# A change to a kernel

A Trainium2 kernel in Tile for eight cores. Each change is traced through the code before it is run; then its result is given, and at the end why.

## The inputs

From the reference program:

~~~python
kernel_name = 'mk_vit_tower_d1_tok_img1024_r4_b8f14a'
~~~

The reference program's inputs, by name, type and shape, before any split over the cores:

~~~text
x: bfloat16 [64, 3, 64, 64]
L0_tok_W: bfloat16 [256, 768]
L0_tok_b: bfloat16 [256]
L0_tok_pos_emb: bfloat16 [16, 256]
L0_attn_W_DQ: bfloat16 [128, 16]
L0_attn_W_UQ: bfloat16 [16, 128]
L0_attn_W_DKV: bfloat16 [256, 16]
L0_attn_W_UKV: bfloat16 [32, 256]
L0_attn_W_QR: bfloat16 [64, 16]
L0_attn_W_KR: bfloat16 [64, 16]
L0_attn_W_O: bfloat16 [16, 16]
L0_attn_q_norm_w: bfloat16 [16]
L0_attn_k_norm_w: bfloat16 [16]
L0_ffn_W1: bfloat16 [4, 256, 1024]
L0_ffn_b1: bfloat16 [4, 1024]
L0_ffn_W2: bfloat16 [4, 1024, 256]
L0_ffn_b2: bfloat16 [4, 256]
L0_ffn_Wu: bfloat16 [256, 1]
L0_ffn_bu: bfloat16 [1]
~~~

## The kernel

This version passes the check below.

~~~python
import concourse.bass as bass
import concourse.tile as tile
from concourse import mybir
BF = mybir.dt.bfloat16
F32 = mybir.dt.float32
I32 = mybir.dt.int32
ALU = mybir.AluOpType
ACTF = mybir.ActivationFunctionType
AX = mybir.AxisListType
ET = mybir.EngineType
GROUPS = [list(range(8))]
P = 128
EPS_LN = 1e-05
EPS_RMS = 1.1920929e-07
def input_shard_spec():
    return {"x": (("core_a", "core_b", "hbm"), None, None, None)}
def bc(ap, axis, n):
    shape = list(ap.shape)
    shape[axis] = n
    return ap.broadcast_to(shape)
def kernel(tc, ins, outs):
    nc = tc.nc
    out = outs[0]
    ins = {k: v.ap() if hasattr(v, "ap") else v for k, v in ins.items()}
    V, S, G, T = nc.vector, nc.scalar, nc.gpsimd, nc.tensor
    with (
        tc.sbuf_pool(name="cst", bufs=1) as cst,
        tc.sbuf_pool(name="wk", bufs=1) as wk,
        tc.psum_pool(name="ps", bufs=1) as ps,
    ):
        def sb(name, shape, dt=BF):
            return cst.tile(shape, dt, name=name)
        def bank(name, tag, dt=F32):
            return ps.tile([P, 512 if dt == F32 else 1024], dt, name=name, tag=tag)
        every = sb("every", [P, 8, 256])
        osb = sb("osb", [P, 256])
        with tc.manual_schedule(engines={ET.PE, ET.DVE, ET.Activation, ET.Pool, ET.SP}):
            S.preload_act_table_set("natural_log_exp_and_others")
            D = nc.sync
            tw = sb("tw", [P, 2, 768])
            xs = sb("xs", [96, 16, 4, 16])
            twv = ins["L0_tok_W"].rearrange("(t p) f -> p t f", p=P)
            D.dma_start(out=tw[:, :, 0:256], in_=twv[:, :, 0:256])
            S.dma_start(
                out=xs[:].rearrange("p i n j -> p (i n j)"),
                in_=ins["x"].rearrange("b c (n i) w -> (b c n) (i w)", i=16),
            )
            D.dma_start(out=tw[:, :, 256:768], in_=twv[:, :, 256:768])
            dkv = sb("dkv", [P, 2, 16])
            S.dma_start(out=dkv[:], in_=ins["L0_attn_W_DKV"].rearrange("(t p) d -> p t d", p=P))
            dq = sb("dq", [P, 16])
            D.dma_start(out=dq[:], in_=ins["L0_attn_W_DQ"])
            posb = sb("posb", [17, 256])
            S.dma_start(out=posb[0:16, :], in_=ins["L0_tok_pos_emb"])
            D.dma_start(out=posb[16:17, :], in_=ins["L0_tok_b"].rearrange("(o f) -> o f", o=1))
            kr = sb("kr", [64, 16])
            D.dma_start(out=kr[:], in_=ins["L0_attn_W_KR"])
            qr = sb("qr", [64, 16])
            D.dma_start(out=qr[:], in_=ins["L0_attn_W_QR"])
            posc = sb("posc", [P, 256])
            pmb = sb("pmb", [P, 1])
            ji = sb("ji", [P, P], I32)
            G.iota(ji[:], pattern=[[1, P]], base=0, channel_multiplier=0)
            pi = sb("pi", [P, 1], I32)
            G.iota(pi[:], pattern=[[0, 1]], base=0, channel_multiplier=1)
            ti = sb("ti", [P, 4], I32)
            G.iota(ti[:], pattern=[[1, 4]], base=128, channel_multiplier=-1)
            G.memset(posc[:], 0.0)
            G.memset(pmb[:], 0.0)
            uq = sb("uq", [16, 128])
            G.dma_start(out=uq[:], in_=ins["L0_attn_W_UQ"])
            ukv = sb("ukv", [32, 256])
            G.dma_start(out=ukv[:], in_=ins["L0_attn_W_UKV"])
            qw = sb("qw", [P, 16])
            G.dma_start(out=qw[:], in_=bc(ins["L0_attn_q_norm_w"].rearrange("(o f) -> o f", o=1), 0, P))
            kw = sb("kw", [P, 16])
            G.dma_start(out=kw[:], in_=bc(ins["L0_attn_k_norm_w"].rearrange("(o f) -> o f", o=1), 0, P))
            wo = sb("wo", [16, 16])
            G.dma_start(out=wo[:], in_=ins["L0_attn_W_O"])
            w1 = [sb(f"w1_{e}", [P, 2, 1024]) for e in range(4)]
            w2 = [sb(f"w2_{e}", [P, 8, 256]) for e in range(4)]
            G.memset(w1[0][:, 0, 0:1], 0.0)
            b1r = sb("b1r", [32, 128])
            G.dma_start(out=b1r[:], in_=ins["L0_ffn_b1"].rearrange("e (t f) -> (e t) f", f=128))
            wu = sb("wu", [P, 2, 1])
            G.dma_start(out=wu[:], in_=ins["L0_ffn_Wu"].rearrange("(t p) o -> p t o", p=P))
            bu = sb("bu", [P, 1])
            G.dma_start(out=bu[:], in_=bc(ins["L0_ffn_bu"].rearrange("(o f) -> o f", o=1), 0, P))
            b2 = sb("b2", [4, 256])
            G.dma_start(out=b2[:], in_=ins["L0_ffn_b2"])
            nbu = wk.tile([P, 1], F32, name="nbu")
            G.tensor_scalar(nbu[:], bu[:], -1.0, 0.0, ALU.mult, ALU.add)
            def load1(e):
                D.dma_start(out=w1[e][:], in_=ins["L0_ffn_W1"][e].rearrange("(t p) f -> p t f", p=P))
            def load2(e):
                D.dma_start(out=w2[e][:], in_=ins["L0_ffn_W2"][e].rearrange("(t p) d -> p t d", p=P))
            load1(0), load1(1), load2(0), load1(2), load2(1), load1(3), load2(2), load2(3)
            zw = sb("zw", [P, 512])
            V.memset(zw[:], 0.0)
            cen = sb("cen", [P, 2, 256])
            V.memset(cen[:], -1.0 / 256)
            tiny = sb("tiny", [P, P])
            V.memset(tiny[:], 16 * 2.0 ** -23 / 256)
            ones = sb("ones", [P, 1])
            V.memset(ones[:], 1.0 / 256)
            sel = sb("sel", [P, 8, 16])
            V.memset(sel[:], 1.0)
            pif = sb("pif", [P, 1], F32)
            V.tensor_copy(pif[:], pi[:])
            ident = sb("ident", [P, P])
            V.tensor_scalar(ident[:], ji[:], pif[:], None, ALU.is_equal)
            for t in range(2):
                V.tensor_add(cen[:, t, t * P:(t + 1) * P], cen[:, t, t * P:(t + 1) * P], ident[:])
            pd = sb("pd", [P, 2], I32)
            V.tensor_scalar(pd[:, 0:1], pi[:], 4, None, ALU.arith_shift_right)
            V.tensor_scalar(pd[:, 1:2], pi[:], 15, None, ALU.bitwise_and)
            jd = sb("jd", [P, P], I32)
            V.tensor_scalar(jd[:], ji[:], 4, None, ALU.arith_shift_right)
            pdf = sb("pdf", [P, 2], F32)
            V.tensor_copy(pdf[:], pd[:])
            V.tensor_copy(sel[0:16], bc(ident[0:16, 0:16].unsqueeze(1), 1, 8))
            bd = sb("bd", [P, P])
            V.tensor_scalar(bd[:], jd[:], pdf[:, 0:1], None, ALU.is_equal)
            bdv = bd[:].rearrange("p (h q) -> p h q", h=8)
            flat = lambda a: a.rearrange("p a b -> p (a b)")
            warm = [0]
            def dummy(n, cols=512, tag="H"):
                if n:
                    wt = bank(f"warm{warm[0]}", tag)
                    warm[0] += 1
                    for _ in range(n):
                        T.matmul(wt[:, 0:cols], lhsT=zw[:, 0:128], rhs=zw[:, 0:cols], start=True, stop=True)
            def dfill(ns, tag):
                dummy(max(1, int(ns * 1.95) // 192), 192, tag)
            def tr(dst, src, k):
                T.transpose(dst, src, ident[0:k, 0:k])
            def mm(dst, l, r, start=True, stop=True):
                T.matmul(dst, lhsT=l, rhs=r, start=start, stop=stop, skip_group_check=True)
            dq_r = sb("dq_r", [P, 8, 16])
            dkv_r = sb("dkv_r", [P, 2, 8, 16])
            kr_r = sb("kr_r", [P, 8, 16])
            qrw = sb("qrw", [P, 16])
            V.memset(kr_r[64:128], 0.0)
            V.memset(qrw[64:128], 0.0)
            dummy(4)
            twT = [sb(f"twT{c}", [P, 2, 256]) for c in range(3)]
            twTf = [flat(t[:]) for t in twT]
            def prep_w(c, b=None, ihs=(0, 1)):
                b = b or bank(f"pcw{c}", "ABC"[c])
                for ih in ihs:
                    f0 = (c * 2 + ih) * 128
                    for t in range(2):
                        mm(b[:, ih * 256:(ih + 1) * 256], tw[:, t, f0:f0 + 128], cen[:, t, :], t == 0, t == 1)
                return b
            pcw = [prep_w(0)]
            S.copy(twTf[0], pcw[0][:])
            xs2 = [sb(f"xs2_{ih}", [96, 4, 8, 16]) for ih in range(2)]
            xT = [sb(f"xT{ih}", [P, 3, 128]) for ih in range(2)]
            px = []
            for ih in range(2):
                V.tensor_copy(xs2[ih][:].rearrange("p n i j -> p i n j"), xs[:, ih * 8:(ih + 1) * 8])
            for ih in range(2):
                px.append(bank(f"px{ih}", "DE"[ih], BF))
                pxv = px[ih][:, 0:384].rearrange("p (c j b n) -> p j b c n", c=3, j=4, b=8)
                for nj in range(4):
                    tr(pxv[:, nj], xs2[ih][:, nj].rearrange("p i j -> p (i j)"), 96)
            pcw.append(prep_w(1))
            pxo = [px[ih][:, 0:384].rearrange("p (c j m) -> p c m j", c=3, j=4) for ih in range(2)]
            V.tensor_copy(xT[0][:].rearrange("p c (m j) -> p c m j", j=4), pxo[0])
            S.copy(xT[1][:].rearrange("p c (m j) -> p c m j", j=4), pxo[1])
            pw = bank("pw", "H", BF)
            tr(pw[:, 0:16], uq[:], 16)
            tr(pw[:, 16:48], ukv[:, 0:128], 32)
            tr(pw[:, 48:80], ukv[:, 128:256], 32)
            pcw.append(prep_w(2, None, (0,)))
            pcw2b = prep_w(2, bank("pcw2b", "F"), (1,))
            wT = sb("wT", [P, 96])
            S.copy(wT[:, 0:80], pw[:, 0:80])
            uqT = wT[:, 0:16]
            ukvT = wT[:, 16:80].rearrange("p (t m) -> p t m", t=2)
            woT = wT[0:16, 80:96]
            S.copy(twTf[1], pcw[1][:])
            V.tensor_copy(dq_r[:], bc(dq[:].unsqueeze(1), 1, 8))
            V.tensor_copy(dkv_r[:], bc(dkv[:].unsqueeze(2), 2, 8))
            pst = sb("pst", [17, 6], F32)
            V.bn_stats(pst[:], posb[:])
            V.tensor_scalar(kr_r[0:64], bc(kr[:].unsqueeze(1), 1, 8), 2.0 ** -9.5, None, ALU.mult)
            pmv = sb("pmv", [17, 2], F32)
            V.bn_aggr(pmv[:], pst[:])
            V.tensor_mul(qrw[0:64], qr[:], qw[0:64, :])
            V.tensor_scalar(posc[0:17], posb[:], pmv[:, 0:1], None, ALU.subtract)
            qk4 = sb("qk4", [P, 16])
            V.scalar_tensor_tensor(qk4[:], qw[:], 4.0, kw[:], ALU.mult, ALU.mult)
            V.tensor_copy(twTf[2][:, 0:256], pcw[2][:, 0:256])
            S.copy(twTf[2][:, 256:512], pcw2b[:, 256:512])
            pb = bank("pb", "D")
            mm(pb[:, 0:16], flat(dq_r[:]), uqT)
            for t in range(2):
                mm(pb[:, 16:32], flat(dkv_r[:, t]), ukvT[:, t, 0:16], t == 0, t == 1)
            mm(pb[:, 32:48], flat(kr_r[:]), qrw[:])
            hcT = wk.tile([P, 2, P], BF, name="hcT")
            selv = flat(sel[:])
            hb = [bank(f"hc{g}", "AG"[g]) for g in range(2)]
            def conv(c, g):
                for ih in range(2):
                    mm(hb[g][:, 0:128], twT[c][:, ih, g * P:(g + 1) * P], xT[ih][:, c], c == 0 and ih == 0, c == 2 and ih == 1)
            conv(0, 0), conv(0, 1), conv(1, 0), conv(1, 1)
            for g in range(2):
                mm(hb[g][:, 0:128], posc[:, g * P:(g + 1) * P], selv, False, False)
            conv(2, 0), conv(2, 1)
            pr = sb("pr", [P, 5, 16])
            V.tensor_copy(flat(pr[:, 0:3]), pb[:, 0:48])
            V.tensor_mul(pr[:, 3], pb[:, 16:32], qk4[:])
            abd = sb("abd", [P, 5, 8, 16])
            V.tensor_tensor(
                abd[:, 0:4], bc(pr[:, 0:4].unsqueeze(2), 2, 8), bc(bdv.unsqueeze(1), 1, 4), ALU.mult
            )
            A = [flat(abd[:, i]) for i in range(5)]
            V.tensor_copy(hcT[:, 0], hb[0][:, 0:128])
            S.copy(hcT[:, 1], hb[1][:, 0:128])
            pa = bank("pa", "E")
            for t in range(2):
                mm(pa[0:16, 0:128], ukvT[:, t, 16:32], flat(dkv_r[:, t]), t == 0, t == 1)
            av_r = sb("av_r", [16, 128])
            S.mul(av_r[:], pa[0:16, 0:128], 2.0 ** -9.5)
            pwo = bank("pwo", "H", BF)
            tr(pwo[0:16, 0:16], wo[:], 16)
            S.copy(wT[0:16, 80:96], pwo[0:16, 0:16])
            V.tensor_copy(pmb[0:17], pmv[:, 0:1])
            sqh = wk.tile([P, 2, P], BF, name="sqh")
            sqs = wk.tile([P, P], BF, name="sqs")
            pqk, sq, ss, rs = [], [], [], []
            for g in range(2):
                b = bank(f"pqk{g}", "FB"[g])
                for i, a in enumerate((0, 1, 3)):
                    mm(b[:, i * 128:(i + 1) * 128], A[a], hcT[:, g], i == 0, i == 2)
                pqk.append(b)
                V.tensor_mul(sqh[:, g], hcT[:, g], hcT[:, g])
                sq.append(wk.tile([P, 256], BF, name=f"sq{g}"))
            for g in range(2):
                S.activation(sq[g][:], pqk[g][:, 0:256], ACTF.Square)
            pH = [bank(f"pH{g}", "HG"[g]) for g in range(2)]
            def embed(g):
                d = pH[g][:, 0:128]
                mm(d, selv, posc[:, g * P:(g + 1) * P], True, False)
                for c in range(3):
                    for ih in range(2):
                        mm(d, xT[ih][:, c], twT[c][:, ih, g * P:(g + 1) * P], False, False)
            def fill(ns):
                cols = int(ns * 1.95)
                while cols > 0:
                    c = min(cols, 192)
                    mm(pH[0][:, 512 - c:512], zw[:, 0:128], zw[:, 0:c], False, False)
                    cols -= c
            V.tensor_add(sqs[:], sqh[:, 0], sqh[:, 1])
            mm(pb[:, 48:64], av_r[:], woT)
            def var_part(g):
                b = bank(f"ss{g}", "CA"[g])
                n = 3 - g
                mm(
                    b[:, 0:n * 128].rearrange("p (a t) -> p a t", a=n), tiny[:],
                    bc(sqs[:].unsqueeze(1), 1, n), True, False,
                )
                ss.append(b)
            embed(0)
            var_part(0)
            mm(ss[0][:, 0:256], bd[:], sq[0][:], False, True)
            var_part(1)
            mm(ss[1][:, 0:256], bd[:], sq[1][:], False, True)
            embed(1)
            fill(200)
            wb = bank("wb", "E")
            for kt_ in range(6):
                for t in range(2):
                    mm(wb[:, kt_:kt_ + 1], tw[:, t, kt_ * 128:(kt_ + 1) * 128], ones[:, 0:1], t == 0, t == 1)
            V.tensor_copy(pr[:, 4], pb[:, 48:64])
            V.tensor_mul(abd[:, 4], bc(pr[:, 4].unsqueeze(1), 1, 8), bdv)
            mneg = sb("mneg", [P, 16])
            V.tensor_scalar(mneg[:], ji[:, 0:16], pdf[:, 1:2], -1e30, ALU.is_gt, ALU.mult)
            nident = sb("nident", [P, P])
            V.tensor_scalar(nident[:], ident[:], -1.0, None, ALU.mult)
            tm = sb("tm", [P, 4], I32)
            V.tensor_scalar(tm[:], ti[:], 3, None, ALU.bitwise_and)
            thr4 = sb("thr4", [P, 4], F32)
            V.tensor_scalar(thr4[:], tm[:], 0.25, None, ALU.mult)
            inv = sb("inv", [P, 4], F32)
            V.tensor_scalar(inv[:], tm[:], 1.0, None, ALU.add)
            V.reciprocal(inv[:], inv[:])
            pw2 = bank("pw2", "D", BF)
            tr(pw2[:, 0:32], b1r[:], 32)
            wbs = sb("wbs", [P, 6])
            b1T = sb("b1T", [P, 32], F32)
            for g in range(2):
                n = (3 - g) * 128
                l = wk.tile([P, n], F32, name=f"lns{g}")
                r = wk.tile([P, n], BF, name=f"rs{g}")
                S.activation(l[:], ss[g][:, 0:n], ACTF.Ln, bias=16 * EPS_RMS * EPS_LN)
                S.activation(r[:], l[:], ACTF.Exp, scale=-0.5)
                rs.append(r)
            rr = rs[0][:, 256:384]
            qk = [wk.tile([P, 2, P], BF, name=f"qk{g}") for g in range(2)]
            qe = [wk.tile([P, 8, 8, 16], BF, name=f"qe{g}") for g in range(2)]
            zr = wk.tile([P, 2, P], BF, name="zr")
            kt = [wk.tile([P, P], BF, name=f"kt{g}") for g in range(2)]
            vv = [wk.tile([P, 8, 16], BF, name=f"vv{g}") for g in range(2)]
            def scale_qk(g):
                V.tensor_mul(
                    qk[g][:], pqk[g][:, 0:384].rearrange("p (a t) -> p a t", a=3)[:, 0:3:2],
                    rs[g][:, 0:256].rearrange("p (a t) -> p a t", a=2),
                )
            def expand_q(g):
                V.tensor_tensor(
                    qe[g][:], bc(qk[g][:, 0].rearrange("p (b q) -> p b q", b=8).unsqueeze(2), 2, 8),
                    bc(bdv.unsqueeze(1), 1, 8), ALU.mult,
                )
            scale_qk(0)
            V.tensor_mul(zr[:], hcT[:], bc(rr.unsqueeze(1), 1, 2))
            S.copy(wbs[:], wb[:, 0:6])
            S.copy(b1T[:], pw2[:, 0:32])
            expand_q(0)
            scale_qk(1)
            pkv = []
            for g in range(2):
                b = bank(f"pkv{g}", "ED"[g])
                mm(b[:, 0:128], A[2], zr[:, g], True, False)
                mm(b[:, 128:256], zr[:, g], A[4], False, True)
                S.copy(kt[g][:], b[:, 0:128])
                pkv.append(b)
            expand_q(1)
            for g in range(2):
                S.copy(flat(vv[g][:]), pkv[g][:, 128:256])
            for c in range(3):
                for ih in range(2):
                    k = c * 2 + ih
                    mm(pH[0][:, 201:202], xT[ih][:, c], wbs[:, k:k + 1], False, False)
            mm(pH[0][:, 201:202], selv, pmb[:], False, False)
            fill(350)
            pS = [bank(f"pS{g}", "FB"[g]) for g in range(2)]
            for g in range(2):
                mm(
                    pS[g][:, 0:128].rearrange("p (b k) -> p b k", b=8), ident[:],
                    bc(mneg[:].unsqueeze(1), 1, 8), True, False,
                )
                for bi in range(8):
                    c = slice(bi * 16, (bi + 1) * 16)
                    mm(pS[g][:, c], flat(qe[g][:, bi]), kt[g][:, c], False, False)
                    mm(pS[g][:, c], flat(qe[g][:, bi]), qk[g][:, 1, c], False, False)
                if g == 0:
                    fill(300)
            mx = [wk.tile([P, 8], BF, name=f"mx{g}") for g in range(2)]
            pe = [wk.tile([P, 8, 16], BF, name=f"pe{g}") for g in range(2)]
            sm = [wk.tile([P, 8], F32, name=f"sm{g}") for g in range(2)]
            rd = [wk.tile([P, 8], F32, name=f"rd{g}") for g in range(2)]
            pn = [wk.tile([P, 8, 16], BF, name=f"pn{g}") for g in range(2)]
            sv = [pS[g][:, 0:128].rearrange("p (b k) -> p b k", b=8) for g in range(2)]
            for g in range(2):
                V.tensor_reduce(mx[g][:], sv[g], AX.X, ALU.max)
                mm(sv[g], nident[:], bc(mx[g][:].unsqueeze(2), 2, 16), False, True)
                fill(250 if g == 0 else 650)
                S.activation(flat(pe[g][:]), pS[g][:, 0:128], ACTF.Exp)
            pP = []
            for g in range(2):
                V.tensor_reduce(sm[g][:], pe[g][:], AX.X, ALU.add)
                V.reciprocal(rd[g][:], sm[g][:])
                V.tensor_tensor(pn[g][:], pe[g][:], bc(rd[g][:].unsqueeze(2), 2, 16), ALU.mult)
                pt = bank(f"pP{g}", "CA"[g], BF)
                tr(pt[:, 0:128], flat(pn[g][:]), P)
                pP.append(pt)
                dfill(450 if g == 0 else 250, "E")
            st = wk.tile([P, 2, 6], F32, name="st")
            xb = wk.tile([P, 2, P], BF, name="xb")
            ptes = [wk.tile([P, 8, 8, 16], BF, name=f"pte{g}") for g in range(2)]
            for g in range(2):
                V.tensor_tensor(
                    ptes[g][:], bc(pP[g][:, 0:128].rearrange("p (h q) -> p h q", h=8).unsqueeze(2), 2, 8),
                    bc(bdv.unsqueeze(1), 1, 8), ALU.mult,
                )
                for h in range(8):
                    mm(pH[g][:, h * 16:(h + 1) * 16], flat(ptes[g][:, h]), vv[g][:, h], False, False)
                dfill(200 if g == 0 else 1300, "B")
            for g in range(2):
                V.bn_stats(st[:, g], pH[g][:, 0:128])
            mv = wk.tile([P, 2], F32, name="mv")
            V.bn_aggr(mv[:], st[:])
            l2 = wk.tile([P, 1], F32, name="l2")
            S.activation(l2[:], mv[:, 1:2], ACTF.Ln, bias=EPS_LN)
            r2 = wk.tile([P, 1], F32, name="r2")
            S.activation(r2[:], l2[:], ACTF.Exp, scale=-0.5)
            dr = wk.tile([P, P], BF, name="dr")
            for g in range(2):
                V.tensor_scalar(xb[:, g], pH[g][:, 0:128], mv[:, 0:1], None, ALU.subtract)
            V.tensor_scalar(dr[:], ident[:], r2[:], None, ALU.mult)
            yT = []
            for g in range(2):
                b = bank(f"pT{g}", "EF"[g])
                mm(b[:, 0:128], xb[:, g], dr[:])
                y = wk.tile([P, P], BF, name=f"yT{g}")
                (V.tensor_copy if g == 0 else S.copy)(y[:], b[:, 0:128])
                yT.append(y)
            mh = wk.tile([P, 1], F32, name="mh")
            S.copy(mh[:], pH[0][:, 201:202])
            eu = wk.tile([P, 1], F32, name="eu")
            u = wk.tile([P, 1], F32, name="u")
            uinv = wk.tile([P, 4], F32, name="uinv")
            cf = wk.tile([P, 4], F32, name="cf")
            cfb = wk.tile([P, 4], BF, name="cfb")
            cT = wk.tile([4, 128], BF, name="cT")
            pu = pH[0][:, 200:201]
            pc = pH[0][0:4, 256:384]
            def gate_logit():
                for g in range(2):
                    mm(pu, yT[g][:], wu[:, g, :], False, False)
                S.activation(eu[:], pu, ACTF.Exp, bias=nbu[:], scale=-1.0)
            def gate_weights(step):
                if step == 0:
                    V.tensor_scalar(u[:], eu[:], 1.0, None, ALU.add)
                elif step == 1:
                    V.reciprocal(u[:], u[:])
                elif step == 2:
                    V.tensor_scalar(uinv[:], inv[:], u[:], None, ALU.mult)
                elif step == 3:
                    V.scalar_tensor_tensor(cf[:], thr4[:], u[:], uinv[:], ALU.is_lt, ALU.mult)
                    G.tensor_copy(cfb[:], cf[:])
            def gate_bias():
                mm(pc, cfb[:], ident[:], False, False)
                S.copy(cT[:], pc)
            def gate_bias2():
                for g in range(2):
                    mm(pH[g][:, 0:128], cT[:], b2[:, g * P:(g + 1) * P], False, True)
            acc = wk.tile([P, 256], F32, name="acc")
            hT = [wk.tile([P, 8, 128], BF, name=f"hT{e}") for e in range(4)]
            py = [bank(f"py{e}", "EF"[e % 2]) for e in range(2)]
            ftags = "BCDA"
            cnt = [0]
            def ffn1(e, half, hook=None):
                fb = bank(f"fb{e}{half}", ftags[cnt[0] % 4])
                cnt[0] += 1
                for j in range(4):
                    f = half * 4 + j
                    slot = fb[:, j * 128:(j + 1) * 128]
                    for g in range(2):
                        mm(slot, w1[e][:, g, f * 128:(f + 1) * 128], yT[g][:], g == 0, g == 1)
                for j in range(4):
                    f = half * 4 + j
                    t = e * 8 + f
                    slot = fb[:, j * 128:(j + 1) * 128]
                    if half:
                        S.activation(hT[e][:, f, :], slot, ACTF.Relu, bias=b1T[:, t:t + 1])
                    else:
                        V.tensor_scalar(hT[e][:, f, :], slot, b1T[:, t:t + 1], 0.0, ALU.add, ALU.max)
                        if hook is not None:
                            hook(j)
            def ffn2(e, half):
                for f in range(half * 4, half * 4 + 4):
                    mm(py[e % 2][:, 0:256], hT[e][:, f, :], w2[e][:, f, :], f == 0, f == 7)
            def combine(e):
                dst = osb if e == 3 else acc
                V.scalar_tensor_tensor(dst[:], py[e % 2][:, 0:256], cf[:, e:e + 1], acc[:], ALU.mult, ALU.add)
            ffn1(0, 0)
            ffn1(0, 1)
            gate_logit()
            ffn1(1, 0, gate_weights)
            ffn1(1, 1)
            for e in range(4):
                for half in range(2):
                    ffn2(e, half)
                    if e < 2:
                        ffn1(e + 2, half)
                    if e == 0 and half == 0:
                        gate_bias()
                    if e == 0 and half == 1:
                        gate_bias2()
                        for g in range(2):
                            S.activation(acc[:, g * P:(g + 1) * P], pH[g][:, 0:128], ACTF.Identity, bias=mh[:])
                combine(e)
        with tc.collective(replica_groups=GROUPS, shared_outs=[every[:]], sems=1) as cc:
            (recv,) = cc.sems
            inc = cc.remote_dma_broadcast_einops(every[:], osb[:], remote_sem=recv, repeat="R p f -> S p R f")
            cc.wait_inc(recv, inc, acquire=[every[:]])
        nc.sync.dma_start(
            out=out.rearrange("(r b) t d -> (b t) r d", r=8), in_=every[:],
        )
~~~

## The check

Each version is built for the chip and then run in the instruction-level simulator with its race detector on. The run must end, and the outputs must be finite and agree with the reference within bounds. A version can fail by a data race, a semaphore race, a deadlock, NaN or inf, wrong values, a read of memory that it has not written, or a refusal by the build. The simulator fills memory that was never written with NaN and refuses most reads of bytes that still belong to an earlier tile. Tile gives a tile its slot at its first write; tiles of one tag take their slots in the order in which the code first writes them, while other ready work may be reordered; a deadlock over slots is found when the kernel is built.

## Change 1, to the kernel above

~~~diff
--- before.py
+++ after.py
@@ -1,6 +1,13 @@
 import concourse.bass as bass
 import concourse.tile as tile
 from concourse import mybir
+from concourse.kernels.custom_comms.operand import DstId, remote_transfer
+from concourse.libnrt import (
+    TRN2_NUM_CORES_PER_NODE,
+    PhysicalAddress,
+    get_dma_mask_from_physical,
+    logical_to_physical_core_id,
+)
 BF = mybir.dt.bfloat16
 F32 = mybir.dt.float32
 I32 = mybir.dt.int32
@@ -14,6 +21,16 @@
 EPS_RMS = 1.1920929e-07
 def input_shard_spec():
     return {"x": (("core_a", "core_b", "hbm"), None, None, None)}
+def route_plan(node_id_4):
+    phys = [logical_to_physical_core_id(lg, node_id_4, trn_type="TRN2") for lg in range(TRN2_NUM_CORES_PER_NODE)]
+    plan = {}
+    for first in range(0, TRN2_NUM_CORES_PER_NODE, 8):
+        root = phys[first]
+        masks = [get_dma_mask_from_physical(phys[first + r], root) for r in range(8)]
+        total = sum(m.bit_count() for m in masks)
+        for r in range(8):
+            plan[phys[first + r]] = (r, root, masks[r], total)
+    return plan
 def bc(ap, axis, n):
     shape = list(ap.shape)
     shape[axis] = n
@@ -32,8 +49,8 @@
             return cst.tile(shape, dt, name=name)
         def bank(name, tag, dt=F32):
             return ps.tile([P, 512 if dt == F32 else 1024], dt, name=name, tag=tag)
-        every = sb("every", [P, 8, 256])
-        osb = sb("osb", [P, 256])
+        every = [sb(f"every{g}", [P, 8, P]) for g in range(2)]
+        osb = [sb(f"osb{g}", [P, P]) for g in range(2)]
         with tc.manual_schedule(engines={ET.PE, ET.DVE, ET.Activation, ET.Pool, ET.SP}):
             S.preload_act_table_set("natural_log_exp_and_others")
             D = nc.sync
@@ -88,6 +105,8 @@
             G.dma_start(out=bu[:], in_=bc(ins["L0_ffn_bu"].rearrange("(o f) -> o f", o=1), 0, P))
             b2 = sb("b2", [4, 256])
             G.dma_start(out=b2[:], in_=ins["L0_ffn_b2"])
+            for e in every:
+                G.memset(e[:], 0.0)
             nbu = wk.tile([P, 1], F32, name="nbu")
             G.tensor_scalar(nbu[:], bu[:], -1.0, 0.0, ALU.mult, ALU.add)
             def load1(e):
@@ -450,18 +469,23 @@
                         V.tensor_scalar(hT[e][:, f, :], slot, b1T[:, t:t + 1], 0.0, ALU.add, ALU.max)
                         if hook is not None:
                             hook(j)
+            py3 = [py[1], None]
+            def last_ffn2(g):
+                c = slice(g * P, (g + 1) * P)
+                for f in range(8):
+                    mm(py3[g][:, 0:128], hT[3][:, f, :], w2[3][:, f, c], f == 0, f == 7)
+                V.scalar_tensor_tensor(osb[g][:], py3[g][:, 0:128], cf[:, 3:4], acc[:, c], ALU.mult, ALU.add)
             def ffn2(e, half):
                 for f in range(half * 4, half * 4 + 4):
                     mm(py[e % 2][:, 0:256], hT[e][:, f, :], w2[e][:, f, :], f == 0, f == 7)
             def combine(e):
-                dst = osb if e == 3 else acc
-                V.scalar_tensor_tensor(dst[:], py[e % 2][:, 0:256], cf[:, e:e + 1], acc[:], ALU.mult, ALU.add)
+                V.scalar_tensor_tensor(acc[:], py[e % 2][:, 0:256], cf[:, e:e + 1], acc[:], ALU.mult, ALU.add)
             ffn1(0, 0)
             ffn1(0, 1)
             gate_logit()
             ffn1(1, 0, gate_weights)
             ffn1(1, 1)
-            for e in range(4):
+            for e in range(3):
                 for half in range(2):
                     ffn2(e, half)
                     if e < 2:
@@ -473,10 +497,25 @@
                         for g in range(2):
                             S.activation(acc[:, g * P:(g + 1) * P], pH[g][:, 0:128], ACTF.Identity, bias=mh[:])
                 combine(e)
-        with tc.collective(replica_groups=GROUPS, shared_outs=[every[:]], sems=1) as cc:
-            (recv,) = cc.sems
-            inc = cc.remote_dma_broadcast_einops(every[:], osb[:], remote_sem=recv, repeat="R p f -> S p R f")
-            cc.wait_inc(recv, inc, acquire=[every[:]])
-        nc.sync.dma_start(
-            out=out.rearrange("(r b) t d -> (b t) r d", r=8), in_=every[:],
-        )
+            py3[1] = bank("py3b", "B")
+            for g in range(2):
+                last_ffn2(g)
+        n_arms = 128 if route_plan(0) == route_plan(1) else 256
+        with tc.collective(replica_groups=GROUPS, shared_outs=[e[:] for e in every], sems=2) as cc:
+            for arm in tc.SwitchCoreId([ET.Pool], n=n_arms):
+                plan = route_plan(arm.node_id_4 & 1)
+                rank, root, mask, total = plan[arm.pa.phys]
+                to = PhysicalAddress.from_phys(root)
+                for g in range(2):
+                    cc.remote_dma_fused([
+                        remote_transfer(
+                            dst_ids=[DstId(rid=to.rid, pnc=to.pnc)], dma_engine_mask=mask,
+                            remote_sem=cc.sems[g].sem, src=osb[g][:], dst=every[g][:, rank],
+                        )
+                    ])
+                if rank == 0:
+                    for g in range(2):
+                        cc.wait_inc(cc.sems[g], total, acquire=[every[g][:]])
+        ov = out.rearrange("(r b) t d -> (b t) r d", r=8)
+        for g in range(2):
+            nc.sync.dma_start(out=ov[:, :, g * P:(g + 1) * P], in_=every[g][:])
~~~

### Trace

1. The diff, hunk by hunk.
 - Imports: `remote_transfer`, `DstId`, physical core helpers. No memory.
 - `route_plan`: for each group of 8 logical cores, a table phys -> (rank, root, mask, total).
 - `every`, `osb`: one tile each becomes two, `[P, 8, P]` and `[P, P]`, in pool `cst`.
 - Pool queue: two `G.memset(e[:], 0.0)` before `nbu`.
 - `py3`, `last_ffn2`: expert 3's second layer is split into two column halves, in `py[1]` (tag F) and `py3b` (tag B).
 - `combine` always writes `acc`; the expert loop runs over three experts.
 - Collective: a broadcast on one semaphore becomes sends to one root on two semaphores, inside `SwitchCoreId` arms on Pool. Only rank 0 waits.
 - Output: one DMA becomes two, one per column half.

2. Space and names. `every` was 8*256*2 = 4096 bytes per partition; now it is 2*8*128*2 = 4096. `osb` was 512 bytes; now 2*256 = 512. Names `every0`, `every1`, `osb0` and `osb1` are distinct, so each has its own slot in a pool with `bufs=1`. There is no growth.

3. Does any use of the old names survive? `osb` was read in `combine` (`dst = osb if e == 3 else acc`) and in the collective. Both are rewritten, and `last_ffn2` writes `osb[g][:]`. `every[:]` survives nowhere; all uses index `g` or iterate. This closes.

4. The memsets. `G.memset(e[:], 0.0)` writes bf16 in SBUF from GpSimd, which is legal. The preceding Pool work is DMA issue and the following is `G.tensor_scalar(nbu...)` on other bytes. No later local instruction writes `every`. The two memsets delay `nbu`, which `gate_logit` needs much later; Tile supplies that dependency.

5. Expert loop by hand. At e=0 the loop runs `ffn2(0,0)`, `ffn1(2,0)`, gate bias, `ffn2(0,1)`, `ffn1(3... )`. The call is actually `ffn1(e + 2, half)`, so the second half of trip 0 calls `ffn1(2,1)`; the name just given was wrong. At e=1 the calls are `ffn1(3,0)` and `ffn1(3,1)`. At e=2 there is no `ffn1`. So `hT[3]` is complete before `last_ffn2` in code order, as all eight slices are written by the two halves of `ffn1(3, ...)`.

6. Accumulator. Before trip 0's `combine(0)`, ScalarE writes both halves of `acc` through Identity. `combine(0)`, `combine(1)` and `combine(2)` add experts 0 to 2. `last_ffn2(g)` then reads `acc[:, c]` and forms `py3*cf[:, 3:4] + acc` into `osb[g]`. The sum has all four experts and the halves c = 0:128 and 128:256 cover 256 columns. Its operands are one PSUM tensor, one SBUF tensor and a [P,1] scalar. That is within the one-PSUM-input limit which the Trainium skill's PSUM page sets for VectorE.

7. Bank F. `py[1]` was used by e=1 and read by `combine(1)`. Half 0 of expert 3 writes `py3[0][:, 0:128]` with `f == 0` as start. Is the read of `combine(1)` finished? It is the same tile, so the WAR is tracked. `first_mm` clears the bits of the whole bank, and no other group is open there. Old data in columns 128:256 is not read again. Closed by `f == 0, f == 7`.

8. Bank B. The `ffn1` tags run B, C, D, A over eight calls: (0,0)B, (0,1)C, (1,0)D, (1,1)A, (2,0)B, (2,1)C, (3,0)D, (3,1)A. The last B tile before `py3b` is `fb20`, read by the `V.tensor_scalar` calls that build `hT[2][:, 0:4]`. Those precede expert 2's matmuls, which precede `py3b`'s first write. There is no later B tile, so no slot cycle arises. `py3[1] = bank("py3b", "B")` runs before `last_ffn2(1)`, so the `None` is never indexed. While PE fills B, VectorE reads F for half 0: different banks, no collision.

9. Shapes of the sends. Source `osb[g][:]` is [128,128]; destination `every[g][:, rank]` is [128,128] with row stride 1024 elements. The ranks 0 to 7 write eight disjoint 256-byte pieces per partition, covering the tile. Two values of g use two tiles. No bytes overlap between senders.

10. Semaphores. Core r sends half g with mask `masks[r]` on `cc.sems[g].sem` of the root. The wait is `cc.wait_inc(cc.sems[g], total, ...)`, with `total` the sum of popcounts over eight senders, the root included. Can a partial set satisfy it? If each selected engine posts one increment, the sum is reached only when every selected engine of all eight transfers has posted. This fits the skill's DMA page, where a semaphore counts finished engines and only the full count means landed data. The body of `remote_dma_fused` is not printed, so the one-per-engine unit is not confirmed. Halves cannot mix, because each has its own semaphore.

11. Are the wait and sends blocking each other? Rank 0's Pool arm issues both of its own sends before either wait, and ranks 1 to 7 have no wait on these semaphores in their arms. There is no cycle.

12. Does the root's zero fill race with an arriving write? Both target `every[g]` on rank 0. The collective names `shared_outs=[e[:] for e in every]`, and its ready signals are what peers wait for, so the memset is ordered ahead of a peer's write. The self-send follows on the same core through the same list. After arrival, `acquire=[every[g][:]]` orders the output DMA behind both waits.

13. Arm selection. `n_arms` is 128 when the plans for node parity 0 and 1 agree, else 256. `plan` has a key for each of the node's cores, so `plan[arm.pa.phys]` resolves. Rank is the logical position in the group, the order of `GROUPS`. Sender `osb` writes come from VectorE before the block, so Tile orders them ahead of the Pool sends.

14. Non-root cores. Ranks 1 to 7 receive nothing, and their output DMA reads zeros from the memset. These bytes are written and finite, so no unwritten read occurs. Is zero output on those cores a wrong value? The passing code filled `out` on every core, and the new code fills it correctly on rank 0 only. Which cores' `out` is compared is not shown. The zero fill and the `rank == 0` wait are consistent with a gather to the core whose output is taken. This stays the open risk.

15. Output layout. `ov` is [(b t), r, d]; slices `g*128:(g+1)*128` of d receive `every[g]` of shape [128, 8, 128]. The two DMAs cover disjoint columns of `out`, with 256-byte contiguous rows, legal though short.

16. Weighing. Compute, banks and slots close, and no race or hang was found. The riskiest new access is the remote write into `every[g][:, rank]` on the root, closed by `cc.wait_inc(cc.sems[g], total, acquire=[every[g][:]])` and by `shared_outs`. The remaining hazard is zeros on seven cores, which gives wrong values if every core is compared; the unit of `total` ranks after it. The forecast leans to a pass with that reservation.

Verdict before the run: it passes the check (chance of passing: 62 in 100).

### Result

The version passed the check.

## Why change 1 passed

A near version read memory that it had not written, or went out of bounds:

~~~text
concourse.bass_interp.WorkerFailure: Worker process crashed during simulation: 7 (exit code 1)
Worker 7 raised RuntimeError: Attempt to read data for sbuf tensor every0_103 (id: 6) accessed memory that's uninitialized
~~~

From that version to this one:

~~~diff
--- before.py
+++ after.py
@@ -106,4 +106,6 @@
             b2 = sb("b2", [4, 256])
             G.dma_start(out=b2[:], in_=ins["L0_ffn_b2"])
+            for e in every:
+                G.memset(e[:], 0.0)
             nbu = wk.tile([P, 1], F32, name="nbu")
             G.tensor_scalar(nbu[:], bu[:], -1.0, 0.0, ALU.mult, ALU.add)
~~~

Every core runs the same two output DMAs, `nc.sync.dma_start(out=ov[...], in_=every[g][:])`, but every send goes to `root`. Only rank 0's `every[g]` receives the eight slices. The other seven cores read a tile that no transfer writes, and that is where the version could most easily have broken.

The near version shows it: worker 7 stopped with "Attempt to read data for sbuf tensor every0_103 ... uninitialized". Worker 7 is likely a non-root core. The message names no reader, but the `every[0]` output DMA is the only read printed. The only lines that differ are `for e in every:` and `G.memset(e[:], 0.0)`. They write both tiles on every core, so on a core that receives nothing the later read finds zeros.

The deciding rule is the checker's, shown by the message: a DMA that reads an SBUF tile must find written bytes. The parent was protected by `remote_dma_broadcast_einops`, a push that filled `every` on all eight cores.

On rank 0 `cc.wait_inc` only declares a count and holds no engine, yet it keeps the data right: later reads of the buffers in `acquire=[every[g][:]]` wait for `total`. On the other ranks the join pads the smaller count, so their reads do not hang. The pass shows that zeros from the seven cores are accepted by this check. No chip run of either version is shown.

The trace in hindsight. Step 14 decided it: "These bytes are written and finite, so no unwritten read occurs", resting on the memset of step 4.

Step 3 is false in "`osb` was read in `combine`": `dst = osb if e == 3 else acc` made it the output, so it was written there.

Step 4 is false in "No later local instruction writes `every`": rank 0's own send has `dst=every[g][:, rank]` with itself as root, as step 12 says.

Step 11 reaches a true end, no cycle, but it treats `cc.wait_inc` as a wait that the Pool arm executes. It only declares a count, so it could not hold the sends; the reads after the join are what wait, and on ranks 1 to 7 they depend on its padding.

Step 12 is inexact in "orders the output DMA behind both waits": there are two output DMAs, and each waits for the count whose `acquire` names its own `every[g]`.

The result settles step 14's doubt about zeros and, for this run, step 10's unit of `total`. Steps 10, 12 and 14 leaned on unprinted code: the send body, the ready signals and which cores are compared.

To carry over. When a broadcast to all cores becomes a gather to one root, check every later read of the receive tile that still runs on the other cores, and find the local write that fills it there.
